# Conditioned transformer block with attention and top-2 mixture-of-experts routing

A Trainium2 kernel in raw Bass, and a series of changes to it. Each change is traced through the code, then its result is given.

The kernel handles 64 sequences in eight groups. Each compute engine runs its own program over the list `ORDER`, interleaving the A steps of one group with the B steps of the group before it. Each of them does a first A pass, with setup work on the tensor, scalar and vector engines, then passes over A of group i and B of group i - 1, then a closing B pass; `Units` counts fills and reads of PSUM banks so that the tensor engine reuses a bank only after its reader is done. The router's rows are scattered by GpSimd into `rows_in`, and a plan made on the vector engine cuts them into 71 tiles of 128 rows. For each tile the sync engine loads rows and first-layer expert weights, the tensor, scalar and vector engines compute, and the sync engine stores into `rows_out`. GpSimd then gathers two rows per token and the vector engine mixes them into the output.

## The inputs

The reference program's inputs, by name, type and shape:

~~~text
x: float32 [64, 64, 256]
itok_B_0_2: int32 [64]
itok_B_0_15: int32 [64]
itok_B_34_63: int32 [64]
fside_Bx16xSxS_0: float32 [64, 16, 64, 64]
itok_B_6_14: int32 [64]
mask_Bx1xSxS_bk0: bool [64, 1, 64, 64]
L0_cond_w1_nr: float32 [256, 256]
L0_cond_b1_nr: float32 [256]
L0_cond_w2_nr: float32 [256, 256]
L0_cond_b2_nr: float32 [256]
L0_cond_w1_tsr: float32 [256, 256]
L0_cond_b1_tsr: float32 [256]
L0_cond_w2_tsr: float32 [256, 256]
L0_cond_b2_tsr: float32 [256]
L0_cond_w1_sr: float32 [256, 512]
L0_cond_b1_sr: float32 [512]
L0_cond_w2_sr: float32 [512, 256]
L0_cond_b2_sr: float32 [256]
L0_cond_w3_sr: float32 [256, 256]
L0_cond_b3_sr: float32 [256]
L0_cond_gamma: float32 [256]
L0_cond_beta: float32 [256]
L1_cond_down_W: float32 [64, 256]
L1_cond_down_b: float32 [64]
L1_cond_up_W: float32 [256, 64]
L1_cond_up_b: float32 [256]
L1_cond_expert_W: float32 [16, 64, 64]
L1_cond_expert_b: float32 [16, 64]
L1_cond_domain_emb: float32 [16, 64]
L1_cond_ln_gamma: float32 [256]
L1_cond_ln_beta: float32 [256]
L2_cond_W_ada: float32 [256, 512]
L2_cond_b_ada: float32 [512]
L2_cond_Wq: float32 [256, 256]
L2_cond_bq: float32 [256]
L2_cond_Wk: float32 [256, 256]
L2_cond_bk: float32 [256]
L2_cond_Wv: float32 [256, 256]
L2_cond_bv: float32 [256]
L2_cond_Wo: float32 [256, 256]
L2_cond_bo: float32 [256]
L2_cond_W1: float32 [256, 1024]
L2_cond_b1: float32 [1024]
L2_cond_W2: float32 [1024, 256]
L2_cond_b2: float32 [256]
L2_cond_g2: float32 [256]
L2_cond_beta2: float32 [256]
L3_cond_ln_g: float32 [256]
L3_cond_ln_b: float32 [256]
L3_cond_subj_emb: float32 [32, 64]
L3_cond_hyp_w1: float32 [64, 128]
L3_cond_hyp_b1: float32 [128]
L3_cond_hyp_w2: float32 [128, 128]
L3_cond_hyp_b2: float32 [128]
L3_cond_sty_w1: float32 [128, 64]
L3_cond_sty_b1: float32 [64]
L3_cond_sty_w2: float32 [64, 512]
L3_cond_sty_b2: float32 [512]
L3_cond_router_w: float32 [256, 8]
L3_cond_exp_w1: float32 [8, 256, 1024]
L3_cond_exp_b1: float32 [8, 1024]
L3_cond_exp_w2: float32 [8, 1024, 256]
L3_cond_exp_b2: float32 [8, 256]
~~~

## The kernel

This version passes the check below. Parts that the changes do not touch are left out, as marked.

~~~python
import concourse.bass as bass
from concourse import mybir
from contextlib import ExitStack
F32 = mybir.dt.float32
BF16 = mybir.dt.bfloat16
I32 = mybir.dt.int32
U32 = mybir.dt.uint32
U8 = mybir.dt.uint8
ALU = mybir.AluOpType
ACT = mybir.ActivationFunctionType
AX = mybir.AxisListType
B, S, D = 64, 64, 256
P = 128
DC = D // P
GB = 8
GT = GB * S
NG = B // GB
TT = GT // P
NT = B * S // P
H, HD = 16, 16
FF = 1024
FC = FF // P
A1 = 64
ND = 16
NE, TOPK = 8, 2
NSUB, SE, SH = 32, 64, 128
CAP = B * S + P
MT = TOPK * B * S // P + NE - 1
MTP = MT + 1
EPS, EPS_T = 1e-5, 1e-8
NEG = -1e30
MAGIC = 12582912.0
INV2PI, PI = 0.15915494309189535, 3.141592653589793
C1, C2, C3 = 6.28125, 0.0019350051879882812, 3.0199159819e-07
A_UNITS = ([(f"xT{c}", "dve", (c,)) for c in range(2)]
# ... lines 36 to 42 left out
B_UNITS = ([u for s in range(2) for u in
# ... lines 44 to 53 left out
ORDER = ["B.s0", "A.xT", "A.hid0", "B.m0", "A.hid1", "B.p0", "B.s1", "A.sr2", "B.m1", "A.out", "B.p1", "A.r0", "B.o", "A.x1",
         "B.r2", "A.dn", "B.h3", "A.ex", "B.f1a", "A.up", "B.f1b", "A.r1", "B.f2", "B.r3", "A.x2",
         "A.q", "B.h4", "A.k", "B.lg", "A.v0", "B.rk", "A.v1", "B.ct"]
class Units:
    def __init__(self, units, banks, filled, read_by):
        self.units, self.banks, self.filled_sem, self.read_by = units, banks, filled, read_by
        self.at = {n: k for k, (n, _, _) in enumerate(units)}
    def filled(self, i, name):
        return self.filled_sem, i * len(self.units) + (self.at[name] + 1)
    def read(self, i, name):
        who = self.units[self.at[name]][1]
        mine = [n for n, w, _ in self.units if w == who]
        return self.read_by[who], i * len(mine) + (mine.index(name) + 1)
    def wait_free(self, pe, i, name):
# ... lines 68 to 78 left out
        for same, j in last.values():
            pe.wait_ge(*self.read(i if same else i - 1, self.units[j][0]))
    def bank(self, name):
        return self.banks[:, self.units[self.at[name]][2][0], :]
    def fill(self, ins):
        ins.then_inc(self.filled_sem, 1)
    def done(self, ins, name):
        ins.then_inc(self.read_by[self.units[self.at[name]][1]], 1)
VECS = [("L0_cond_b1_nr", 2), ("L0_cond_b2_nr", 2), ("L0_cond_b1_tsr", 2), ("L0_cond_b2_tsr", 2),
# ... lines 88 to 92 left out
HALVES = ["L1_cond_down_b", "L3_cond_sty_b1"]
ROW, NROWS = {}, 0
# ... lines 95 to 97 left out
for _name in HALVES:
    ROW[_name] = NROWS
    NROWS += 1
def part(i, n, at=0, size=None):
    size = n if size is None else size
    if isinstance(i, int):
        return slice(i * n + at, i * n + at + size)
    return bass.ds(i * n + at, size)
def wait_apart(engine, semaphore, value):
    if not isinstance(value, int):
        value = engine.to_reg(value)
        engine.wait_ge(semaphore, 1)
    engine.wait_ge(semaphore, value)
def build(nc, t):
    ctx = ExitStack()
    with ctx:
        def sb(name, shape, dt=F32):
            return ctx.enter_context(nc.sbuf_tensor(name, shape, dt))
        sems = {}
        def sem(name):
            if name not in sems:
                sems[name] = ctx.enter_context(nc.semaphore(name))
            return sems[name]
        def dram(name):
            return nc.dram_tensor(name, DRAMS[name], F32, kind="Internal").ap()
        DRAMS = {"rows_in": [NE * CAP, D], "rows_out": [MT * P, D]}
        rows_in = dram("rows_in")
        rows_out = dram("rows_out")
        ident = sb("ident", [P, P])
        upper = sb("upper", [P, P], BF16)
        ones = sb("ones", [P, P], BF16)
        head_half = sb("head_half", [P, 2])
        pidx = sb("pidx", [P, 1])
        pidx_i = sb("pidx_i", [P, 2], I32)
        iot = sb("iot", [P, 2, MTP])
        eoff = sb("eoff", [P, NE])
        mhalf = sb("mhalf", [P, DC * GB])
        colv = sb("colv", [P, NROWS])
# ... lines 136 to 153 left out
        xsT = wff[:, 2 * D:4 * D].rearrange("p (a n) -> p a n", a=2)
        ys = wff[:, 4 * D:6 * D].rearrange("p (a n) -> p a n", a=2)
        got = wff[:, 8 * D:16 * D].rearrange("p (t k n) -> p t k n", t=4, k=2)
        fin = wat[:, 0:4 * D].rearrange("p (t n) -> p t n", t=4)
# ... lines 158 to 160 left out
        g1row, be1row, bvrow = (sb(n, [P, D]) for n in ("g1row", "be1row", "bvrow"))
        mneg = sb("mneg", [P, B // 2, S], BF16)
        ints = sb("ints", [P, 4, B], I32)
        idf = sb("idf", [P, 4, B])
        mcond = sb("mcond", [P, 3, B])
        bsel0 = sb("bsel0", [P, DC, B])
        bsel1 = sb("bsel1", [A1, B])
        widx = sb("widx", [1, B], I32)
        ada = sb("ada", [P, 4, B])
        sty = sb("sty", [P, 4, B])
        xres = sb("xres", [P, NT, D])
        slot = sb("slot", [P, NT, TOPK])
        slot2 = sb("slot2", [P, NT * TOPK])
        slot_u = sb("slot_u", [P, NT, TOPK], U32)
        gate = sb("gate", [P, NT, TOPK])
        base = sb("base", [P, NE])
        early = sb("early", [P, NE * FC * D])
        w2all = early[:, :].rearrange("p (e n) -> p e n", n=D)
        def cut(k, n, shape, whole=early, parts=P):
            v = whole[0:parts, k * 512:k * 512 + n]
            names = "abcd"[:len(shape)]
            if len(shape) == 1:
                return v
            return v.rearrange(f"p ({' '.join(names)}) -> p {' '.join(names)}", **dict(zip(names, shape)))
        xin = cut(0, 1024, [TT, D])
# ... lines 186 to 218 left out
        mi8 = sb("mi8", [P, TT, NE], U32)
        mif = sb("mif", [P, TT, TOPK])
        oh = sb("oh", [P, TOPK, TT, NE])
        picked = sb("picked", [P, TT, NE], BF16)
        gd, ge, gp = (sb(n, [P, TT]) for n in ("gd", "ge", "gp"))
        cm = sb("cm", [P, TOPK, TT, NE])
        cmix = sb("cmix", [P, TT, NE])
        pos = sb("pos", [P, TT, NE])
        posk = sb("posk", [P, TOPK, TT, NE])
        idx = sb("idx", [P, TT, TOPK], U32)
        ctT = cut(6, 512, [GT], late, NE)
        cnt = sb("cnt", [P, NE])
        plan_space = sc[:, :, :, :].rearrange("p a h k -> p (a h k)")
        plan = {n: plan_space[:, k * MTP:(k + 1) * MTP]
                for k, n in enumerate(("e", "start", "over", "src"))}
        pl8 = {n: sb(f"pl8_{n}", [P, NE]) for n in ("n", "incl", "one", "shift", "step")}
        pl1 = sb("pl1", [P, 2])
        pge = plan_space[:, 4 * MTP:(4 + NE) * MTP].rearrange("p (t e) -> p t e", e=NE)
        meta = sb("meta", [P, 2, MTP], I32)
        padp = sb("padp", [P, NE])
        padu = sb("padu", [P, NE], U32)
        b1c = sb("b1c", [P, 2, FC])
        idxc = sb("idxc", [P, 4, TOPK], U32)
        zrow = plan_space[:, 900:900 + D]
        later = plan_space[:, 1200:1200 + NT * TOPK * NE].rearrange("p (n e) -> p n e", e=NE)
        vec = sc[:, 0, 0:2, :].rearrange("p a b -> p (a b)")
        eb1r = sc[0:NE * FC, 0, 2:4, :].rearrange("p a b -> p (a b)")
        upW = sc[:, 0, 4:6, :]
        downW = sc[0:A1, 0, 6:10, :].rearrange("p a b -> p (a b)")
        expW = sc[0:A1, 1, :, :]
        mask8 = pT[:, 2, :].bitcast(U8).rearrange("p (n k) -> p n k", k=S)
        semb = sc[0:NSUB, 0, 10, :]
        expb = sc[0:ND, 0, 11, :]
        demb = sc[0:ND, 0, 12, :]
        hw1 = pT[0:SE, 0, 0:SH]
        hw2 = pT[:, 0, SH:2 * SH]
        sw1 = pT[:, 0, 2 * SH:2 * SH + SH // 2]
# ... lines 256 to 259 left out
        PA = ctx.enter_context(nc.psum_tensor("banks_a", [P, 4, 512], F32))
        PB = ctx.enter_context(nc.psum_tensor("banks_b", [P, 4, 512], F32))
# ... lines 262 to 265 left out
        def over_tokens(ap, n=GB):
            return ap.unsqueeze(2).broadcast_to([ap.shape[0], n, S])
        block = ctx.enter_context(nc.Block())
        NVEC = len(VECS) + len(HALVES)
        W_A = [("w1nr", w1nr, "L0_cond_w1_nr"), ("w1ts", w1ts, "L0_cond_w1_tsr"), ("w1sr", w1sr, "L0_cond_w1_sr"),
# ... lines 271 to 276 left out
        def _(sp):
# ... lines 278 to 301 left out
            for dst, name in ((semb, "L3_cond_subj_emb"), (hw1, "L3_cond_hyp_w1"), (hw2, "L3_cond_hyp_w2"),
                              (sw1, "L3_cond_sty_w1"), (sw2, "L3_cond_sty_w2")):
                sp.dma_start(dst, t[name]).then_inc(sem("tab_loaded"), 16)
            for dst, name in W_L2:
                sp.dma_start(dst, kview(name)).then_inc(sem("l2_loaded"), 16)
            sp.dma_start(wrt[:, :, :], kview("L3_cond_router_w")).then_inc(sem("l3_loaded"), 16)
            sp.dma_start(b2e[:, :], t["L3_cond_exp_b2"]).then_inc(sem("l3_loaded"), 16)
            def load_bias(i, duo):
                for b in range(4):
                    sp.dma_start(bias[(b % 2) * S:(b % 2 + 1) * S, duo, b // 2, :, :],
                                 bias_v[4 * duo + b, :, part(i, 1), :, :].rearrange("q g h k -> q (g h) k"))\
                        .then_inc(sem(f"bias_loaded{duo}"), 16)
            for duo in range(2):
                load_bias(0, duo)
            with sp.Fori(1, NG) as i:
                sp.wait_ge(*ua.read(i - 1, "y1"))
                sp.dma_start(xin, x_v[:, part(i, TT), :]).then_inc(sem("x_loaded"), 16)
                for duo in range(2):
                    sp.wait_ge(sem("scored"), 2 * i + (duo - 1))
                    load_bias(i, duo)
            sp.wait_ge(*ub.read(NG - 1, "cx1"))
            sp.wait_ge(*ub.filled(NG - 1, "cx1"))
            for e in range(NE):
                sp.dma_start(w2all[:, e * FC:(e + 1) * FC, :],
                             t["L3_cond_exp_w2"][e].rearrange("(c p) n -> p c n", p=P)).then_inc(sem("w2_loaded"), 16)
            sp.wait_ge(sem("plan_ready"), 1)
            sp.wait_ge(sem("scattered"), 16 * (NG * TT * TOPK + NE))
            def load_tile(t_, k):
                e = sp.value_load(meta[0:1, 0, part(t_, 1)], min_val=0, max_val=NE - 1)
                r = sp.value_load(meta[0:1, 1, part(t_, 1)], min_val=0, max_val=(NE * CAP) - P)
                sp.dma_start(w1slot[k], t["L3_cond_exp_w1"][bass.ds(e, 1), :, :].rearrange("e (k p) n -> p (e k) n", p=P))\
                    .then_inc(sem(f"w1_loaded{k}"), 16)
                sp.dma_start(xs[:, k, :], rows_in[bass.ds(r, P), :]).then_inc(sem(f"xs_loaded{k}"), 16)
            def store_tile(t_, k):
                sp.wait_ge(sem("y_copied"), t_ + 1)
                sp.dma_start(rows_out[part(t_, P), :], ys[:, k, :]).then_inc(sem(f"y_stored{k}"), 16)
            load_tile(0, 0)
            load_tile(1, 1)
            with sp.Fori(1, (MT - 1) // 2) as j:
                for k in range(2):
                    sp.wait_ge(sem("g1_filled"), 4 * j + 2 * (k - 1))
                    load_tile(2 * j + k, k)
                    store_tile(2 * j + (k - 2), k)
            sp.wait_ge(sem("g1_filled"), 2 * (MT - 2))
            load_tile(MT - 1, 0)
            for t_ in range(MT - 3, MT):
                store_tile(t_, t_ % 2)
            out_v = t["out"].rearrange("b s d -> (b s) d").rearrange("(n p) d -> p n d", p=P)
            def store_out(g, k):
                sp.wait_ge(sem("mixed"), 4 * g + (k + 1))
                sp.dma_start(out_v[:, part(g, 4, k, 1), :], fin[:, k:k + 1, :]).then_inc(sem(f"out_stored{k}"), 16)
            with sp.Fori(0, NT // 4) as g:
                for k in range(4):
                    store_out(g, k)
            for k in range(4):
                sp.wait_ge(sem(f"out_stored{k}"), 16 * (NT // 4))
        @block.tensor
        def _(pe):
            mm = nc.tensor.matmul
            def dense(u, i, name, pairs, rows=P, cols=slice(0, GT)):
                u.wait_free(pe, i, name)
                o = u.bank(name)[0:rows, cols]
                for k, (a, b) in enumerate(pairs):
                    last = mm(o, a, b, start=(k == 0), stop=(k == len(pairs) - 1))
                u.fill(last)
            def to_rows(u, i, names, src):
                for n, name in enumerate(names):
                    u.wait_free(pe, i, name)
                    for h in range(2):
# ... lines 371 to 374 left out
                    u.fill(last)
            def from_rows(u, i, names, src):
                for c, name in enumerate(names):
                    u.wait_free(pe, i, name)
# ... lines 379 to 384 left out
            def a_xT(i):
                if ready0(i):
                    pe.wait_ge(sem("ident_ready"), 1)
                pe.wait_ge(sem("x_loaded"), 16 * i + 16)
                from_rows(ua, i, ["xT0", "xT1"], xin)
# ... lines 390 to 399 left out
            def a_hid1(i):
                if ready0(i):
                    pe.wait_ge(sem("w1sr_loaded"), 16)
                for c in range(4):
                    dense(ua, i, f"sr{c}", [(w1sr[:, k, ck(c)], xT[:, k, :]) for k in range(2)])
# ... lines 405 to 418 left out
            def a_r0(i):
                pe.wait_ge(*ua.read(i, "y1"))
                to_rows(ua, i, ["r00", "r01"], xT)
            def a_x1(i):
                pe.wait_ge(*ua.read(i, "r01"))
                from_rows(ua, i, ["x10", "x11"], nrow)
            def a_dn(i):
                if ready0(i):
                    pe.wait_ge(sem("setup_read"), 3)
                pe.wait_ge(*ua.read(i, "x11"))
                dense(ua, i, "dn", [(downT[:, k, :], x1T[:, k, :]) for k in range(2)], A1)
# ... lines 430 to 437 left out
            def a_up(i):
                pe.wait_ge(*ua.read(i, "ex"))
                for c in range(2):
                    dense(ua, i, f"u{c}", [(upT[:, ck(c)], he[:, :])])
            def a_r1(i):
                pe.wait_ge(*ua.read(i, "u1"))
                to_rows(ua, i, ["r10", "r11"], x1T)
            def a_x2(i):
                pe.wait_ge(sem("n2_ready"), i + 1)
                from_rows(ua, i, ["x20", "x21"], nrow)
# ... lines 448 to 453 left out
            def a_k(i):
                for c in range(2):
                    dense(ua, i, f"k{c}", [(wk[:, k, ck(c)], xmT[:, k, :]) for k in range(2)])
# ... lines 457 to 506 left out
            def b_o(i):
                pe.wait_ge(*ub.read(i, "cx1"))
                for c in range(2):
                    dense(ub, i, f"o{c}", [(wo[:, k, ck(c)], ctxT[:, k, :]) for k in range(2)])
            def b_r2(i):
                pe.wait_ge(*ub.read(i, "o1"))
                to_rows(ub, i, ["r20", "r21"], x3T)
            def b_h3(i):
                pe.wait_ge(*ub.read(i, "r21"))
                from_rows(ub, i, ["h30", "h31"], n3row)
            def b_f1(i, chunks):
                pe.wait_ge(*ub.read(i, "h31"))
                for f in chunks:
                    dense(ub, i, f"f{f}", [(wf1[:, k, ck(f)], h3T[:, k, :]) for k in range(2)])
            def b_f2(i):
                pe.wait_ge(*ub.read(i, "f7"))
                for c in range(2):
                    dense(ub, i, f"g{c}", [(wf2[:, k, ck(c)], fT[:, k, :]) for k in range(FC)])
            def b_r3(i):
                pe.wait_ge(*ub.read(i, "g1"))
                to_rows(ub, i, ["r30", "r31"], x3T)
            def b_h4(i):
                pe.wait_ge(*ub.read(i, "r31"))
                from_rows(ub, i, ["h40", "h41"], n4row)
# ... lines 531 to 570 left out
            def setup_cols():
                pe.wait_ge(sem("ident_ready"), 1)
                pe.wait_ge(sem("vec_loaded"), 16 * NVEC)
                nc.tensor.transpose(PB[:, 0, 0:P], vec, ident[:, :]).then_inc(sem("setup_filled"), 1)
# ... lines 575 to 610 left out
                        last = mm(PB[:, 3, m * B:(m + 1) * B], sw2[:, ck(m)], scr(7)[0:SE, :], start=True, stop=True)
                last.then_inc(sem("setup_filled"), 1)
            setup = {"A.xT": setup_cols, "A.hid0": setup_l1, "A.sr2": setup_ada, "A.out": lambda: setup_sty(0),
                     "A.r0": lambda: setup_sty(1), "A.x1": lambda: setup_sty(2), "A.ex": lambda: setup_sty(3),
                     "A.up": lambda: setup_sty(4)}
            for s in ORDER:
                if s[0] == "A":
                    steps[s](0)
                    if s in setup:
                        setup[s]()
            pe.wait_ge(sem("setup_read"), 7)
            pe.wait_ge(sem("l3_loaded"), 32)
            for s in ORDER:
                if s[2] != "m":
                    steps[s](1 if s[0] == "A" else 0)
            with pe.Fori(2, NG) as i:
                for s in ORDER:
                    if s[2] != "m":
                        steps[s](i if s[0] == "A" else i - 1)
            for s in ORDER:
                if s[0] == "B" and s[2] != "m":
                    steps[s](NG - 1)
            bank8 = lambda k: (PA if k < 4 else PB)[:, k % 4, :]
            def up(t_, k, first=False):
                pe.wait_ge(sem(f"xs_loaded{k}"), 8 * (t_ - k) + 16)
                if not first:
                    pe.wait_ge(sem("xsT_copied"), t_ - 1)
                for c in range(DC):
# ... lines 639 to 642 left out
                for h in range(2):
                    if not first:
                        pe.wait_ge(sem(f"hid_done{h}"), t_ - 1)
                    for f in range(4 * h, 4 * h + 4):
                        for c in range(DC):
                            last = mm(bank8(2 + 2 * k + h)[:, ck(f % 4)], w1slot[k][:, c, ck(f)], xsT[:, k, ck(c)],
                                      start=(c == 0), stop=(c == 1))
                    last.then_inc(sem("g1_filled"), 1)
                last = None
            def down(t_, k, first=False):
                e = pe.value_load(meta[0:1, 0, part(t_, 1)], min_val=0, max_val=NE - 1)
                if not first:
                    pe.wait_ge(sem("y_copied"), t_ - 1)
# ... lines 656 to 661 left out
                last.then_inc(sem("y_filled"), 1)
            pe.wait_ge(*ub.read(NG - 1, "b21"))
            pe.wait_ge(*ub.read(NG - 1, "hr1"))
            pe.wait_ge(sem("plan_ready"), 1)
            pe.wait_ge(sem("w2_loaded"), 16 * NE)
            up(0, 0, True)
# ... lines 668 to 677 left out
        def _(act):
            def acts(out, src, func, **kw):
                return nc.scalar.activation(out, src, func, **kw)
            for n, dst, name in W_A:
                act.dma_start(dst, kview(name)).then_inc(sem(f"{n}_loaded"), 16)
            def gelu(u, i, name, out, bias_col, func=ACT.Gelu, rows=P):
                act.wait_ge(*u.filled(i, name))
                u.done(acts(out, u.bank(name)[0:rows, :], func, bias=bias_col), name)
            def affine(u, i, name, out, g, b):
                act.wait_ge(*u.filled(i, name))
                u.done(acts(out, u.bank(name), ACT.Identity, bias=b, scale=g), name)
# ... lines 689 to 694 left out
            def a_hid1(i):
                for c in range(4):
                    gelu(ua, i, f"sr{c}", hs[:, c, :], col("L0_cond_b1_sr", c))
            def a_sr2(i):
                for c in range(2):
                    gelu(ua, i, f"su{c}", hs2[:, c, :], col("L0_cond_b2_sr", c))
            def a_x1(i):
                for c in range(2):
                    affine(ua, i, f"x1{c}", x1T[:, c, :], col("L0_cond_gamma", c), col("L0_cond_beta", c))
            def a_dn(i):
                gelu(ua, i, "dn", hd[:, :], col("L1_cond_down_b", parts=A1), rows=A1)
# ... lines 706 to 711 left out
            def b_s(i, duo):
                act.wait_ge(sem("centered"), 2 * i + (duo + 1))
                acts(sc[:, :, :, :], sc[:, :, :, :], ACT.Exp).then_inc(sem("exped"), 1)
# ... lines 715 to 721 left out
            def b_h3(i):
                for c in range(2):
                    affine(ub, i, f"h3{c}", h3T[:, c, :], col("L2_cond_g2", c), col("L2_cond_beta2", c))
            def b_f1(i, chunks):
                for f in chunks:
                    gelu(ub, i, f"f{f}", fT[:, f, :], col("L2_cond_b1", f), ACT.Gelu_apprx_sigmoid)
            def b_h4(i):
                for c in range(2):
                    affine(ub, i, f"h4{c}", h4T[:, c, :], col("L3_cond_ln_g", c), col("L3_cond_ln_b", c))
            def b_lg(i):
                if not (isinstance(i, int) and i == 0):
                    act.wait_ge(sem("scattered"), 16 * TT * TOPK * i)
                for n in range(2):
                    act.wait_ge(*ub.filled(i, f"hr{n}"))
# ... lines 736 to 743 left out
            def setup_ada():
                act.wait_ge(sem("angle_ready"), 1)
                acts(scr(8, 2 * B), scr(0, 2 * B), ACT.Sin).then_inc(sem("sin_done"), 1)
                act.wait_ge(sem("sin_done"), 1)
                acts(scr(10, 2 * B), scr(8, 2 * B), ACT.Exp, scale=-1.0).then_inc(sem("silu_exp"), 1)
            def setup_sty():
                act.wait_ge(sem("abs_ready"), 1)
                acts(scr(12, 2 * B), scr(12, 2 * B), ACT.Exp, scale=-1.0).then_inc(sem("sp_exp"), 1)
                act.wait_ge(sem("sp_exp"), 1)
                acts(scr(14, 2 * B), scr(12, 2 * B), ACT.Ln, bias=1.0).then_inc(sem("sp_ln"), 1)
            setup = {"A.sr2": setup_ada, "A.v1": setup_sty}
            for s in ORDER:
                if s in steps and s[0] == "A":
                    steps[s](0)
                if s in setup:
                    setup[s]()
            for s in ORDER:
                if s in steps:
                    steps[s](1 if s[0] == "A" else 0)
            with act.Fori(2, NG) as i:
                for s in ORDER:
                    if s in steps:
                        steps[s](i if s[0] == "A" else i - 1)
            for s in ORDER:
                if s in steps and s[0] == "B":
                    steps[s](NG - 1)
            bank8 = lambda k: (PA if k < 4 else PB)[:, k % 4, :]
            def relu(t_, k, first=False):
                act.wait_ge(sem("b1_ready"), t_ + 1)
                if not first:
                    act.wait_ge(sem("y_filled"), t_ - 1)
                for h in range(2):
                    act.wait_ge(sem("g1_filled"), 2 * t_ + (h + 1))
                    for f in range(4 * h, 4 * h + 4):
                        last = acts(hid[:, k, f, :], bank8(2 + 2 * k + h)[:, (f % 4) * P:(f % 4 + 1) * P], ACT.Relu,
# ... lines 779 to 781 left out
            relu(1, 1, True)
            with act.Fori(1, (MT - 1) // 2) as j:
                for k in range(2):
                    relu(2 * j + k, k)
            relu(MT - 1, 0)
        @block.vector
        def _(v):
            ts, tt, stt, cp = v.tensor_scalar, v.tensor_tensor, v.scalar_tensor_tensor, v.tensor_copy
            once = [0]
            def link(ins):
                once[0] += 1
                ins.then_inc(sem("dve_setup"), 1)
                v.wait_ge(sem("dve_setup"), once[0])
            def after(ins, name, value):
                ins.then_inc(sem(name), 1)
                wait_apart(v, sem(name), value)
# ... lines 798 to 809 left out
                def wait(n):
                    if n % 2 == 0:
                        v.wait_ge(*u.filled(i, units[n // 2]))
# ... lines 813 to 820 left out
            def a_xT(i):
                for c in range(2):
                    v.wait_ge(*ua.filled(i, f"xT{c}"))
                    ua.done(cp(xT[:, c, :], ua.bank(f"xT{c}")), f"xT{c}")
            def a_out(i):
                v.wait_ge(sem("xb_ready"), i + 1)
                for c in range(2):
                    v.wait_ge(*ua.filled(i, f"y{c}"))
                    ua.done(tt(xT[:, c, :], ua.bank(f"y{c}"), xb[:, c, :], ALU.add), f"y{c}")
            def a_r0(i):
                normalise(i, ua, ["r00", "r01"], "A", "l0", nrow, EPS)
            def a_ex(i):
                v.wait_ge(*ua.filled(i, "ex"))
                ua.done(tt(by_seq(he[:, :]), by_seq(ua.bank("ex")[0:A1, :]), over_tokens(bsel1[:, part(i, GB)]), ALU.add), "ex")
            def a_up(i):
                for c in range(2):
                    v.wait_ge(*ua.filled(i, f"u{c}"))
                    ua.done(stt(x1T[:, c, :], ua.bank(f"u{c}"), col("L1_cond_up_b", c), x1T[:, c, :], ALU.add, ALU.add), f"u{c}")
# ... lines 839 to 871 left out
            def b_s(i, duo):
# ... lines 873 to 879 left out
                v.wait_ge(*ub.read(i, f"sc{duo}"))
                v.reduce_max(smx[:, :, :], sc[:, :, :, :], axis=AX.X).then_inc(sem("scored"), 1)
            def b_m(i, duo):
                v.wait_ge(sem("exped"), 2 * i + (duo + 1))
                after(v.reduce_sum(ssum[:, :, :], sc[:, :, :, :], axis=AX.X), "summed", 2 * i + (duo + 1))
                v.reciprocal(rsum[:, :, :], ssum[:, :, :]).then_inc(sem("rsum_ready"), 1)
            def b_p(i, duo):
                for k in (0, 2):
                    v.wait_ge(*ub.filled(i, f"pt{duo}{k}"))
                    ub.done(cp(pT[:, k, :], ub.bank(f"pt{duo}{k}")), f"pt{duo}{k}")
            def b_o(i):
                for c in range(2):
                    v.wait_ge(*ub.filled(i, f"o{c}"))
                    ub.done(stt(x3T[:, c, :], ub.bank(f"o{c}"), col("L2_cond_bo", c), xmT[:, c, :], ALU.add, ALU.add), f"o{c}")
            def b_r2(i):
                normalise(i, ub, ["r20", "r21"], "B", "l3", n3row, EPS)
            def b_f2(i):
                for c in range(2):
                    v.wait_ge(*ub.filled(i, f"g{c}"))
                    ub.done(stt(x3T[:, c, :], ub.bank(f"g{c}"), col("L2_cond_b2", c), x3T[:, c, :], ALU.add, ALU.add), f"g{c}")
            def b_r3(i):
                def keep():
                    for k in range(2):
                        last = cp(xres[:, part(i, TT, 2 * k, 2), :], ub.bank(f"r3{k}").rearrange("p (a d) -> p a d", a=2))
                    last.then_inc(sem("xres_ready"), 1)
# ... lines 905 to 929 left out
            def b_lg(i):
# ... lines 931 to 936 left out
                for n in range(TT):
                    last = v.max_index(mi8[:, n, :], mx8[:, n, :], lgs[:, n, :])
                tt(gd[:, :], mx8[:, :, 1], mx8[:, :, 0], ALU.subtract).then_inc(sem("gate_diff"), 1)
                v.wait_ge(sem("gate_diff"), i + 1)
                after(cp(mif[:, :, :], mi8[:, :, 0:TOPK]), "top_index", i + 1)
# ... lines 942 to 957 left out
            def b_rk(i):
# ... lines 959 to 970 left out
                if not (isinstance(i, int) and i == 0):
                    wait_apart(v, sem("scattered"), 16 * TT * TOPK * i)
                cp(idx[:, :, :], slot[:, part(i, TT), :]).then_inc(sem("idx_ready"), 1)
            def b_ct(i):
                v.wait_ge(*ub.filled(i, "ct"))
# ... lines 976 to 1003 left out
            v.wait_ge(sem("setup_filled"), 1)
            cp(colv[:, :], PB[:, 0, 0:NROWS]).then_inc(sem("setup_read"), 1)
            v.wait_ge(sem("setup_read"), 1)
            ts(bq4[:, :], colv[:, ROW["L2_cond_bq"]:ROW["L2_cond_bq"] + 2], HD ** -0.5, None, ALU.mult).then_inc(sem("bq4_ready"), 1)
# ... lines 1008 to 1015 left out
            def setup_l1():
# ... lines 1017 to 1025 left out
                link(ts(scr(18), scr(18), float(ND), None, ALU.add))
                cp(widx[:, :], scr(18)[0:1, :]).then_inc(sem("widx_ready"), 1)
                v.wait_ge(sem("setup_filled"), 3)
                cp(eb1[:, :], PB[:, 1, 0:NE * FC])
                cp(downT[:, :, :], PB[:, 1, P:2 * P].rearrange("p (k a) -> p k a", k=2))
                cp(upT[:, :], PB[0:A1, 1, 2 * P:4 * P]).then_inc(sem("setup_read"), 1)
                v.wait_ge(sem("setup_filled"), 4)
                cp(expT[:, 0:ND, :], PB[0:A1, 2:4, :].rearrange("p a (b c) -> p (a b) c", c=A1))
                cp(expT[:, ND, :], ident[0:A1, 0:A1]).then_inc(sem("setup_read"), 1)
                v.wait_ge(sem("setup_filled"), 5)
                cp(bsel1[:, :], PB[0:A1, 0, P:P + B]).then_inc(sem("setup_read"), 1)
            def setup_angles():
                link(ts(scr(20), idf[:, 2, :], 0.01, 4000.0, ALU.mult, ALU.mult))
# ... lines 1039 to 1085 left out
                v.wait_ge(sem("setup_read"), 7)
            setup = {"A.xT": setup_l1, "A.hid0": setup_angles, "A.sr2": setup_ada, "A.out": lambda: setup_sty(0),
                     "A.r0": lambda: setup_sty(1), "A.x1": lambda: setup_sty(2), "A.ex": lambda: setup_sty(3),
                     "A.v1": lambda: setup_sty(4)}
            v.wait_ge(sem("ident_ready"), 1)
            for s in ORDER:
                if s in steps and s[0] == "A":
                    if s == "A.ex" or s == "A.v0":
                        v.wait_ge(sem("rows_loaded"), 48)
                    steps[s](0)
                if s in setup:
                    setup[s]()
            for s in ORDER:
                if s in steps:
                    steps[s](1 if s[0] == "A" else 0)
            with v.Fori(2, NG) as i:
                for s in ORDER:
                    if s in steps:
                        steps[s](i if s[0] == "A" else i - 1)
            for s in ORDER:
                if s in steps and s[0] == "B":
                    steps[s](NG - 1)
            v.wait_ge(*ub.read(NG - 1, "rk"))
            v.memset(zrow, 0.0).then_inc(sem("zrow_ready"), 1)
            link(tt(cnt[:, :], base[:, :], eoff[:, :], ALU.subtract))
            link(ts(padp[:, :], base[:, :], pidx[:, 0:1], None, ALU.add))
            cp(padu[:, :], padp[:, :]).then_inc(sem("pads_ready"), 1)
            n8, incl = pl8["n"][:, :], pl8["incl"][:, :]
            v.memset(pl8["one"][:, :], 1.0)
            link(ts(n8, cnt[:, :], float(P - 1), 1.0 / P, ALU.add, ALU.mult))
            link(ts(n8, n8, -255.0 / 512, MAGIC, ALU.add, ALU.add))
            link(ts(n8, n8, MAGIC, None, ALU.subtract))
            link(v.tensor_tensor_scan(incl, pl8["one"][:, :], n8, 0.0, ALU.mult, ALU.add))
            tile = iot[:, 0, :]
            e, start, over, src = (plan[k] for k in ("e", "start", "over", "src"))
            seven = lambda a: a[:, 0:NE - 1].unsqueeze(1).broadcast_to([P, MTP, NE - 1])
            ge7 = pge[:, :, 0:NE - 1]
            link(tt(ge7, tile.unsqueeze(2).broadcast_to([P, MTP, NE - 1]), seven(pl8["incl"][:, :]), ALU.is_ge))
            link(v.reduce_sum(e, ge7, axis=AX.X))
            link(tt(ge7, ge7, seven(pl8["n"][:, :]), ALU.mult))
            link(v.reduce_sum(start, ge7, axis=AX.X))
            link(ts(pl1[:, 0:1], pl8["incl"][:, NE - 1:NE], -1.0, None, ALU.add))
            link(tt(pl1[:, 1:2], pl1[:, 0:1], pl8["incl"][:, NE - 2:NE - 1], ALU.max))
            link(ts(over, tile, pl1[:, 1:2], 0.0, ALU.subtract, ALU.max))
            link(tt(start, tile, start, ALU.subtract))
            link(tt(start, start, over, ALU.subtract))
            link(ts(src, e, float(CAP), None, ALU.mult))
            link(stt(src, start, float(P), src, ALU.mult, ALU.add))
            cp(meta[:, 0, :], e)
            link(cp(meta[:, 1, :], src))
            shift, step = pl8["shift"][:, :], pl8["step"][:, :]
            link(ts(shift, n8, float(P), -float(CAP), ALU.mult, ALU.add))
            cp(step[:, 1:NE], shift[:, 0:NE - 1])
            link(v.memset(step[:, 0:1], 0.0))
            slots = slot[:, :, :].rearrange("p n k -> p (n k)")
            wide = lambda a: a.unsqueeze(1).broadcast_to([P, NT * TOPK, NE])
            link(tt(later, slots.unsqueeze(2).broadcast_to([P, NT * TOPK, NE]), wide(eoff[:, :]), ALU.is_ge))
            link(tt(later, later, wide(step), ALU.mult))
            link(v.reduce_sum(slot2[:, :], later, axis=AX.X))
            link(tt(slot2[:, :], slot2[:, :], slots, ALU.add))
            cp(slot_u[:, :, :].rearrange("p n k -> p (n k)"), slot2[:, :]).then_inc(sem("plan_ready"), 1)
            bank8 = lambda k: (PA if k < 4 else PB)[:, k % 4, :]
            def turn(t_, k, first=False):
                v.wait_ge(sem("xsT_filled"), t_ + 1)
                if not first:
                    v.wait_ge(sem("g1_filled"), 2 * (t_ - 1))
                cp(xsT[:, k, :], bank8(k)[:, 0:D]).then_inc(sem("xsT_copied"), 1)
            def take(t_, k, first=False):
                v.wait_ge(sem("y_filled"), t_ + 1)
                if not first:
                    v.wait_ge(sem(f"y_stored{k}"), 8 * (t_ - k))
                cp(ys[:, k, :], bank8(6 + k)[:, 0:D]).then_inc(sem("y_copied"), 1)
            turn(0, 0, True)
            turn(1, 1, True)
            take(0, 0, True)
            turn(2, 0)
            take(1, 1, True)
            with v.Fori(1, (MT - 1) // 2) as j:
                for k in range(2):
                    turn(2 * j + (k + 1), 1 - k)
                    take(2 * j + k, k)
            take(MT - 1, 0)
            def mix(g, k):
                v.wait_ge(sem(f"gathered{k}"), 32 * g + 32)
                if not (isinstance(g, int) and g == 0):
                    v.wait_ge(sem(f"out_stored{k}"), 16 * g)
                stt(part1[:, k, :], got[:, k, 0, :], gate[:, part(g, 4, k, 1), 0:1].rearrange("p a b -> p (a b)"),
                    xres[:, part(g, 4, k, 1), :].rearrange("p a b -> p (a b)"), ALU.mult, ALU.add).then_inc(sem("mixed_first"), 1)
                v.wait_ge(sem("mixed_first"), 4 * g + (k + 1))
                stt(fin[:, k, :], got[:, k, 1, :], gate[:, part(g, 4, k, 1), 1:2].rearrange("p a b -> p (a b)"),
# ... lines 1176 to 1182 left out
        def _(g):
# ... lines 1184 to 1193 left out
            def rstd(s, i, tag):
                g.wait_ge(sem(f"{tag}_var"), i + 1)
                g.tensor_tensor(rs[s][:, :], ve[s][:, :], mhalf[:, 0:TT], ALU.pow).then_inc(sem(f"{tag}_rstd"), 1)
            def masked(i, ap, k):
                return g.tensor_tensor(by_seq(ap), by_seq(ap), over_tokens(mcond[:, k, part(i, GB)]), ALU.mult)
# ... lines 1199 to 1211 left out
            def a_mask1(i):
                for c in range(2):
                    wait_apart(g, *ua.read(i, f"su{c}"))
                    last = masked(i, hs2[:, c, :], 2)
                last.then_inc(sem("hidden_masked"), 1)
# ... lines 1217 to 1226 left out
            def a_r1(i):
                rstd("A", i, "l1")
                g.wait_ge(*ua.read(i, "r11"))
                wide = lambda r: r[:, :].unsqueeze(1).broadcast_to([P, TT, D])
                g.tensor_tensor(x2row, nrow, wide(g1row), ALU.mult).then_inc(sem("x2_scaled"), 1)
                g.wait_ge(sem("x2_scaled"), i + 1)
                g.tensor_tensor(x2row, x2row, wide(be1row), ALU.add).then_inc(sem("x2_ready"), 1)
                rstd("A", i, "l2")
            def bias_mask(i, duo):
# ... lines 1236 to 1240 left out
            def b_s(i, duo):
                bias_mask(i, duo)
                g.wait_ge(sem("scored"), 2 * i + (duo + 1))
                wide = smx[:, :, :].unsqueeze(3).broadcast_to([P, 2, H, S])
                g.tensor_tensor(sc[:, :, :, :], sc[:, :, :, :], wide, ALU.subtract).then_inc(sem("centered"), 1)
            def b_m(i, duo):
                g.wait_ge(sem("rsum_ready"), 2 * i + (duo + 1))
                wide = rsum[:, :, :].unsqueeze(3).broadcast_to([P, 2, H, S])
                g.tensor_tensor(sc[:, :, :, :], sc[:, :, :, :], wide, ALU.mult).then_inc(sem("probs_ready"), 1)
            def b_h4(i):
                g.wait_ge(sem("t_var"), i + 1)
                f = lambda k: tst[k][:, :, :].rearrange("p a b -> p (a b)")
                g.tensor_tensor(f("rstd"), f("var"), mhalf[:, :], ALU.pow).then_inc(sem("t_rstd"), 1)
            def b_rk(i):
                wait_apart(g, *ub.read(i, "hr1"))
                g.wait_ge(sem("idx_ready"), i + 1)
                for n in range(TT):
                    for k in range(TOPK):
                        g.indirect_dma_start(out=rows_in, out_offset=bass.IndirectOffsetOnAxis(ap=idx[:, n, k:k + 1], axis=0),
                                             in_=hrow[:, n, :], in_offset=None).then_inc(sem("scattered"), 16)
            steps = {"A.xT": a_xb, "A.hid0": a_mask0, "A.sr2": a_mask1, "A.r0": lambda i: rstd("A", i, "l0"),
                     "A.x1": a_wsel, "A.r1": a_r1, "B.s0": lambda i: b_s(i, 0), "B.s1": lambda i: b_s(i, 1),
                     "B.m0": lambda i: b_m(i, 0), "B.m1": lambda i: b_m(i, 1), "B.r2": lambda i: rstd("B", i, "l3"),
                     "B.r3": lambda i: rstd("B", i, "l4"), "B.h4": b_h4, "B.rk": b_rk}
            for s in ORDER:
                if s in steps and s[0] == "A":
                    if s == "A.r0":
                        g.wait_ge(sem("mhalf_ready"), 1)
                    if s == "A.r1":
                        g.wait_ge(sem("rows_loaded"), 48)
                    steps[s](0)
            g.wait_ge(sem("mneg_ready"), 1)
            for s in ORDER:
                if s in steps:
                    steps[s](1 if s[0] == "A" else 0)
            with g.Fori(2, NG) as i:
                for s in ORDER:
                    if s in steps:
                        steps[s](i if s[0] == "A" else i - 1)
            for s in ORDER:
                if s in steps and s[0] == "B":
                    steps[s](NG - 1)
            g.wait_ge(sem("zrow_ready"), 1)
            g.wait_ge(sem("pads_ready"), 1)
            for e in range(NE):
                g.indirect_dma_start(out=rows_in, out_offset=bass.IndirectOffsetOnAxis(ap=padu[:, e:e + 1], axis=0),
                                     in_=zrow, in_offset=None).then_inc(sem("scattered"), 16)
            g.wait_ge(sem("plan_ready"), 1)
            def bias_of(t_, k, first=False):
                e = g.value_load(meta[0:1, 0, part(t_, 1)], min_val=0, max_val=NE - 1)
                if not first:
                    g.wait_ge(sem("hid_done1"), t_ - 1)
                g.tensor_copy(b1c[:, k, :], eb1[:, bass.ds(e * FC, FC)]).then_inc(sem("b1_ready"), 1)
            bias_of(0, 0, True)
            bias_of(1, 1, True)
            with g.Fori(1, (MT - 1) // 2) as j:
                for k in range(2):
                    bias_of(2 * j + k, k)
            bias_of(MT - 1, 0)
            g.wait_ge(sem("y_stored0"), 16 * (MT // 2 + 1))
            g.wait_ge(sem("y_stored1"), 16 * (MT // 2))
            def gather(q, k):
                if not (isinstance(q, int) and q == 0):
                    g.wait_ge(sem("mixed"), 4 * q + (k - 3))
                    g.wait_ge(sem(f"gathered{k}"), 32 * q)
                g.tensor_copy(idxc[:, k:k + 1, :], slot_u[:, part(q, 4, k, 1), :]).then_inc(sem("idxc_ready"), 1)
                wait_apart(g, sem("idxc_ready"), 4 * q + (k + 1))
                for m in range(TOPK):
# ... lines 1309 to 1316 left out
def kernel(**inputs):
# ... lines 1318 to 1322 left out
    for name in inputs:
        a = np.ascontiguousarray(inputs[name])
        arrays[name] = a
        tensors[name] = nc.dram_tensor(name, a.shape, mybir.dt.from_np(a.dtype), kind="ExternalInput").ap()
    half = D // 2
    arrays["freqs"] = np.exp(np.arange(half, dtype=np.float32) * np.float32(-np.log(10000.0) / (half - 1)))
    tensors["freqs"] = nc.dram_tensor("freqs", (half,), F32, kind="ExternalInput").ap()
    tensors["out"] = nc.dram_tensor("out", (B, S, D), F32, kind="ExternalOutput").ap()
# ... lines 1331 to 1334 left out
~~~

## The check

Each version is built for the chip and then run in the instruction-level simulator with its race detector on. The run must end, and the outputs must be finite and agree with the reference within bounds. A version can fail by a data race (a PSUM bank conflict among them), a semaphore race, a deadlock, NaN or inf, wrong values, a read of memory that it has not written, or a refusal by the build. The simulator fills memory that was never written with NaN and refuses most reads of bytes that still belong to an earlier tile.

## Change 1, to the kernel above

~~~diff
--- before.py
+++ after.py
@@ -757,10 +757,7 @@
                     steps[s](0)
                 if s in setup:
                     setup[s]()
-            for s in ORDER:
-                if s in steps:
-                    steps[s](1 if s[0] == "A" else 0)
-            with act.Fori(2, NG) as i:
+            with act.Fori(1, NG) as i:
                 for s in ORDER:
                     if s in steps:
                         steps[s](i if s[0] == "A" else i - 1)
~~~

The change removes the scalar engine's separately unrolled second pass and starts its loop at 1, so that pass now runs with a register index. Two things are to be checked: whether the `scattered` wait in `b_lg` can be satisfied for group 0 when its index is a register, and whether the loop's first iteration issues the same steps and semaphore counts as the unrolled pass.

A register index fails the test `isinstance(i, int) and i == 0`, so `act.wait_ge(sem("scattered"), 16 * TT * TOPK * i)` is now issued for group 0, with the value 16 * 4 * 2 * 0 = 0. The call is a plain `wait_ge`; no `engine.wait_ge(semaphore, 1)` from `wait_apart` precedes it, and a counter at 0 meets it. Group 1 asks for 128. GpSimd's `b_rk` for group 0 issues 4 * 2 scatters of 16 each, which is 128. They need `idx_ready` at 1, and the vector engine posts that without a `scattered` wait, since its own pass still uses the integer 0. The wait can be met.

The removed pass called `steps[s](1 if s[0] == "A" else 0)` over `ORDER`. At i = 1 the loop calls `steps[s](i if s[0] == "A" else i - 1)` over the same list: A at 1, B at 0. `filled` yields the same numbers from a register, and `done` adds 1 per unit. One pass plus i = 2 to 7 becomes i = 1 to 7, seven passes either way, so every counter reaches the same total.

Verdict: it passes the check.

Result: the version passed the check.

## Change 2, to the kernel above

~~~diff
--- before.py
+++ after.py
@@ -120,7 +120,7 @@
             return sems[name]
         def dram(name):
             return nc.dram_tensor(name, DRAMS[name], F32, kind="Internal").ap()
-        DRAMS = {"rows_in": [NE * CAP, D], "rows_out": [MT * P, D]}
+        DRAMS = {"rows_in": [NE * CAP, D], "rows_out": [NE * CAP + MT * P, D]}
         rows_in = dram("rows_in")
         rows_out = dram("rows_out")
         ident = sb("ident", [P, P])
@@ -170,7 +170,6 @@
         sty = sb("sty", [P, 4, B])
         xres = sb("xres", [P, NT, D])
         slot = sb("slot", [P, NT, TOPK])
-        slot2 = sb("slot2", [P, NT * TOPK])
         slot_u = sb("slot_u", [P, NT, TOPK], U32)
         gate = sb("gate", [P, NT, TOPK])
         base = sb("base", [P, NE])
@@ -230,17 +229,16 @@
         cnt = sb("cnt", [P, NE])
         plan_space = sc[:, :, :, :].rearrange("p a h k -> p (a h k)")
         plan = {n: plan_space[:, k * MTP:(k + 1) * MTP]
-                for k, n in enumerate(("e", "start", "over", "src"))}
-        pl8 = {n: sb(f"pl8_{n}", [P, NE]) for n in ("n", "incl", "one", "shift", "step")}
+                for k, n in enumerate(("e", "start", "over", "src", "dump", "idle", "dst"))}
+        pl8 = {n: sb(f"pl8_{n}", [P, NE]) for n in ("n", "incl", "one")}
         pl1 = sb("pl1", [P, 2])
-        pge = plan_space[:, 4 * MTP:(4 + NE) * MTP].rearrange("p (t e) -> p t e", e=NE)
-        meta = sb("meta", [P, 2, MTP], I32)
+        pge = plan_space[:, 7 * MTP:(7 + NE) * MTP].rearrange("p (t e) -> p t e", e=NE)
+        meta = sb("meta", [P, 3, MTP], I32)
         padp = sb("padp", [P, NE])
         padu = sb("padu", [P, NE], U32)
         b1c = sb("b1c", [P, 2, FC])
         idxc = sb("idxc", [P, 4, TOPK], U32)
-        zrow = plan_space[:, 900:900 + D]
-        later = plan_space[:, 1200:1200 + NT * TOPK * NE].rearrange("p (n e) -> p n e", e=NE)
+        zrow = plan_space[:, 1280:1280 + D]
         vec = sc[:, 0, 0:2, :].rearrange("p a b -> p (a b)")
         eb1r = sc[0:NE * FC, 0, 2:4, :].rearrange("p a b -> p (a b)")
         upW = sc[:, 0, 4:6, :]
@@ -333,8 +331,9 @@
                     .then_inc(sem(f"w1_loaded{k}"), 16)
                 sp.dma_start(xs[:, k, :], rows_in[bass.ds(r, P), :]).then_inc(sem(f"xs_loaded{k}"), 16)
             def store_tile(t_, k):
+                r = sp.value_load(meta[0:1, 2, part(t_, 1)], min_val=0, max_val=NE * CAP + (MT - 1) * P)
                 sp.wait_ge(sem("y_copied"), t_ + 1)
-                sp.dma_start(rows_out[part(t_, P), :], ys[:, k, :]).then_inc(sem(f"y_stored{k}"), 16)
+                sp.dma_start(rows_out[bass.ds(r, P), :], ys[:, k, :]).then_inc(sem(f"y_stored{k}"), 16)
             load_tile(0, 0)
             load_tile(1, 1)
             with sp.Fori(1, (MT - 1) // 2) as j:
@@ -620,10 +619,7 @@
                         setup[s]()
             pe.wait_ge(sem("setup_read"), 7)
             pe.wait_ge(sem("l3_loaded"), 32)
-            for s in ORDER:
-                if s[2] != "m":
-                    steps[s](1 if s[0] == "A" else 0)
-            with pe.Fori(2, NG) as i:
+            with pe.Fori(1, NG) as i:
                 for s in ORDER:
                     if s[2] != "m":
                         steps[s](i if s[0] == "A" else i - 1)
@@ -1117,7 +1113,7 @@
             link(ts(n8, n8, MAGIC, None, ALU.subtract))
             link(v.tensor_tensor_scan(incl, pl8["one"][:, :], n8, 0.0, ALU.mult, ALU.add))
             tile = iot[:, 0, :]
-            e, start, over, src = (plan[k] for k in ("e", "start", "over", "src"))
+            e, start, over, src, dump, idle, dst = (plan[k] for k in ("e", "start", "over", "src", "dump", "idle", "dst"))
             seven = lambda a: a[:, 0:NE - 1].unsqueeze(1).broadcast_to([P, MTP, NE - 1])
             ge7 = pge[:, :, 0:NE - 1]
             link(tt(ge7, tile.unsqueeze(2).broadcast_to([P, MTP, NE - 1]), seven(pl8["incl"][:, :]), ALU.is_ge))
@@ -1127,23 +1123,19 @@
             link(ts(pl1[:, 0:1], pl8["incl"][:, NE - 1:NE], -1.0, None, ALU.add))
             link(tt(pl1[:, 1:2], pl1[:, 0:1], pl8["incl"][:, NE - 2:NE - 1], ALU.max))
             link(ts(over, tile, pl1[:, 1:2], 0.0, ALU.subtract, ALU.max))
+            ts(idle, tile, pl1[:, 0:1], None, ALU.is_gt)
+            ts(dump, tile, float(P), float(NE * CAP), ALU.mult, ALU.add)
             link(tt(start, tile, start, ALU.subtract))
             link(tt(start, start, over, ALU.subtract))
             link(ts(src, e, float(CAP), None, ALU.mult))
             link(stt(src, start, float(P), src, ALU.mult, ALU.add))
+            link(tt(dump, dump, src, ALU.subtract))
+            link(tt(dump, dump, idle, ALU.mult))
+            link(tt(dst, dump, src, ALU.add))
             cp(meta[:, 0, :], e)
-            link(cp(meta[:, 1, :], src))
-            shift, step = pl8["shift"][:, :], pl8["step"][:, :]
-            link(ts(shift, n8, float(P), -float(CAP), ALU.mult, ALU.add))
-            cp(step[:, 1:NE], shift[:, 0:NE - 1])
-            link(v.memset(step[:, 0:1], 0.0))
-            slots = slot[:, :, :].rearrange("p n k -> p (n k)")
-            wide = lambda a: a.unsqueeze(1).broadcast_to([P, NT * TOPK, NE])
-            link(tt(later, slots.unsqueeze(2).broadcast_to([P, NT * TOPK, NE]), wide(eoff[:, :]), ALU.is_ge))
-            link(tt(later, later, wide(step), ALU.mult))
-            link(v.reduce_sum(slot2[:, :], later, axis=AX.X))
-            link(tt(slot2[:, :], slot2[:, :], slots, ALU.add))
-            cp(slot_u[:, :, :].rearrange("p n k -> p (n k)"), slot2[:, :]).then_inc(sem("plan_ready"), 1)
+            cp(meta[:, 1, :], src)
+            link(cp(meta[:, 2, :], dst))
+            cp(slot_u[:, :, :], slot[:, :, :]).then_inc(sem("plan_ready"), 1)
             bank8 = lambda k: (PA if k < 4 else PB)[:, k % 4, :]
             def turn(t_, k, first=False):
                 v.wait_ge(sem("xsT_filled"), t_ + 1)
~~~

The change stores expert tiles in an enlarged `rows_out` at rows from `meta[:, 2, :]`, copies `slot` into `slot_u`, and starts the tensor engine's loop at 1. Two things are to be checked: whether every `rows_out` row that `slot_u` names is written by `store_tile` and not overwritten by idle tiles, and whether `wait_free` gives satisfiable, sufficient waits for group 0 with a register index.

`cp(idx[:, :, :], slot[:, part(i, TT), :])` puts tokens into `rows_in` at `slot`. `n8` rounds each expert's rows up to whole tiles, so every slot lies in a live tile, which loads from `src` and, with `idle` 0, stores at `dst` = `src`. Idle tiles store at 33792 + 128 * t, while slots stay below 8 * 4224 = 33792; tile 70 ends at 42880, the new row count. `idle` and `dump` carry no `link`, but four linked operations, each followed by a wait for it, precede their first reader. The first place holds.

`wait_free` waits on `self.read(i if same else i - 1, self.units[j][0])`, where `read` gives i * len(mine) + index + 1. At group 0, a `same` entry gives index + 1, posted by a reader within that pass. Other entries use -1 and give index + 1 - len(mine), here zero, so they pass at once. No earlier B group exists to protect, and `pe.wait_ge(sem("setup_read"), 7)` precedes the loop. For those other entries, A group 1 asks for group 0's reads, posted in the first A pass.

Verdict: it passes the check.

Result: the version passed the check.

## Change 3, on top of change 2

~~~diff
--- before.py
+++ after.py
@@ -619,7 +619,10 @@
                         setup[s]()
             pe.wait_ge(sem("setup_read"), 7)
             pe.wait_ge(sem("l3_loaded"), 32)
-            with pe.Fori(1, NG) as i:
+            for s in ORDER:
+                if s[2] != "m":
+                    steps[s](1 if s[0] == "A" else 0)
+            with pe.Fori(2, NG) as i:
                 for s in ORDER:
                     if s[2] != "m":
                         steps[s](i if s[0] == "A" else i - 1)
@@ -1091,10 +1094,7 @@
                     steps[s](0)
                 if s in setup:
                     setup[s]()
-            for s in ORDER:
-                if s in steps:
-                    steps[s](1 if s[0] == "A" else 0)
-            with v.Fori(2, NG) as i:
+            with v.Fori(1, NG) as i:
                 for s in ORDER:
                     if s in steps:
                         steps[s](i if s[0] == "A" else i - 1)
~~~

The change restores the tensor engine's unrolled second pass and folds the vector engine's unrolled pass into a loop that starts at 1. Two things are to be checked: whether the `wait_apart` on `scattered` in the vector engine's `b_rk` can be satisfied for group 0 with a register index, and whether the tensor engine's `filled` and `read` counts still match the vector engine's in that pass.

The guard in the vector engine's `b_rk`, `if not (isinstance(i, int) and i == 0):`, skips the wait only for the Python integer 0. The loop from 1 passes `i - 1`, a register, so `wait_apart(v, sem("scattered"), 16 * TT * TOPK * i)` runs with the value 0. For a value that is no integer, `wait_apart` first issues `engine.wait_ge(semaphore, 1)`.

`scattered` is 0 until GpSimd's `b_rk` for group 0 issues its scatters. Before the first of them that step waits at `g.wait_ge(sem("idx_ready"), i + 1)` for 1. The vector engine posts `idx_ready` from `cp(idx[:, :, :], slot[:, part(i, TT), :])`, the line behind its own wait. The pad scatters need `zrow_ready`, posted after the vector loop. Each engine holds what the other needs.

The tensor engine's pass uses the integers 1 and 0, the vector engine's first trip registers of those values. `filled` and `read` give equal numbers for both, and `done` adds 1 per unit, so these counts match. The kernel deadlocks at `B.rk` of the vector engine's first trip.

Verdict: it deadlocks.

Result: the version deadlocked.

~~~text
DeadlockException: Deadlock detected!
simulate(): machine quiescent with 6 timeline(s) still parked — deadlock:
  Core 0: DVE waits for PL, PL waits for DVE.
  The program has branches, so an instruction said to be still to come may never run.
  Core 0: DVE is stuck at I-3914 (EventSemaphore, just before kernel.py:972): scattered (Sem121) is 0 and must be >= 1. PL I-4684 (DMACopy, kernel.py:1251) would add 16, but comes 1 instruction after I-4683, where PL is stuck; 31 more instructions would add to it.
  Core 0: PL is stuck at I-4683 (RegisterMove, just before kernel.py:1251): idx_ready (Sem224) is 0 and must be >= 1. DVE I-3915 (TensorCopy, kernel.py:972) would add 1, but comes 1 instruction after I-3914, where DVE is stuck; 1 more instruction would add to it.
[cut]
~~~
